# A change to a kernel

A Trainium2 kernel in Tile for eight cores. Each change is traced through the code before it is run; then its result is given, and at the end why.

## The inputs

From the reference program:

~~~python
kernel_name = 'mk_adaln_d1_jaxref_r4_08ee38'
~~~

The reference program's inputs, by name, type and shape, before any split over the cores:

~~~text
L0_attn_x: bfloat16 [4, 1024, 256]
L0_attn_wq: bfloat16 [256, 256]
L0_attn_bq: bfloat16 [256]
L0_attn_wk: bfloat16 [256, 256]
L0_attn_bk: bfloat16 [256]
L0_attn_wv: bfloat16 [256, 256]
L0_attn_bv: bfloat16 [256]
L0_attn_wg: bfloat16 [256, 256]
L0_attn_bg: bfloat16 [256]
L0_attn_wo: bfloat16 [256, 256]
L0_attn_bo: bfloat16 [256]
L0_attn_wd: bfloat16 [16, 256]
L0_attn_bd: bfloat16 [16]
L0_attn_gamma: bfloat16 [256]
L0_attn_beta: bfloat16 [256]
L0_ffn_norm_weight: bfloat16 [256]
L0_ffn_router_w: bfloat16 [8, 256]
L0_ffn_sw1: bfloat16 [256, 1024]
L0_ffn_sb1: bfloat16 [1024]
L0_ffn_sw2: bfloat16 [1024, 256]
L0_ffn_sb2: bfloat16 [256]
L0_ffn_ew1: bfloat16 [8, 256, 1024]
L0_ffn_eb1: bfloat16 [8, 1024]
L0_ffn_ew2: bfloat16 [8, 1024, 256]
L0_ffn_eb2: bfloat16 [8, 256]
L0_c: bfloat16 [4, 256]
L0_wmod: bfloat16 [256, 1536]
~~~

## The kernel

This version passes the check below.

~~~python
import math
from contextlib import ExitStack
import ml_dtypes
import numpy as np
import concourse.bass as bass
import concourse.tile as tile
from concourse import mybir
from concourse.replica_groups import get_cc_xor_peer_info
from concourse.kernels.custom_comms.mesh import tile_mesh_allgather_device
F32 = mybir.dt.float32
BF = mybir.dt.bfloat16
I32 = mybir.dt.int32
U32 = mybir.dt.uint32
ACTF = mybir.ActivationFunctionType
ALU = mybir.AluOpType
AX = mybir.AxisListType
GROUPS = [list(range(8))]
BATCH = ("core_a", "core_b")
L_MIN = 1e-30
L_MAX = 1e30
ALPHA = 0.95
def input_shard_spec():
    d = {"L0_c": (BATCH, None), "L0_attn_x": (BATCH, None, None)}
    for n in ("wq", "wk", "wv", "wg", "wd"):
        d["L0_attn_" + n] = ("hbm", None)
    for n in ("bq", "bk", "bv", "bg", "bd", "gamma", "beta"):
        d["L0_attn_" + n] = ("hbm",)
    return d
def _tables():
    p = np.arange(128)
    pad = np.zeros((128, 2, 2, 4, 32), np.float32)
    blk = np.zeros((128, 4), np.float32)
    for g in range(2):
        for j in range(4):
            for d in range(16):
                f = 16 * (4 * g + j)
                pad[f + d, g, 0, j, d] = 1.0
                if d % 2 == 0:
                    pad[f + d + 1, g, 1, j, d] = -1.0
                else:
                    pad[f + d - 1, g, 1, j, d] = 1.0
    kone = np.zeros((128, 1), np.float32)
    cos = np.zeros((4, 32, 1024))
    sin = np.zeros((4, 32, 1024))
    inv = 1.0 / 10000.0 ** (np.arange(0, 16, 2) / 16.0)
    ang = np.arange(1024)[None, :] * np.concatenate([inv, inv])[:, None]
    cos[:, 0:16] = np.cos(ang)
    sin[:, 0:16] = np.sin(ang)
    cos[:, 16:18] = 1.0
    losel = np.zeros((128, 1), np.float32)
    for j in range(4):
        blk[32 * j:32 * j + 16, j] = 1.0
        kone[32 * j + 16:32 * j + 18] = 1.0
    rope = np.concatenate([cos.reshape(128, 1024), sin.reshape(128, 1024)], 1).astype(ml_dtypes.bfloat16)
    small = np.concatenate([np.eye(128), np.ones((128, 128)), pad.reshape(128, -1), blk], 1).astype(ml_dtypes.bfloat16)
    dlt = (p[:, None] + 128 * np.arange(7)[None, :]).astype(np.float32)
    dpos4 = 4.0 * np.maximum(p[:, None] - p[None, :], 0)
    f32t = np.concatenate(
        [dlt, (128.0 - p)[:, None], kone, np.tile(np.arange(8.0), (128, 1)), dpos4, np.ones((128, 128)) / 16384.0], 1
    ).astype(np.float32)
    krow = (np.arange(1024)[None, :] - p[:, None]).astype(np.float32)
    return rope, small, f32t, krow
def kernel(tc, ins, outs):
    nc = tc.nc
    g_ = lambda n: ins["L0_" + n]
    out = outs[0]
    V, A, G, T = nc.vector, nc.scalar, nc.gpsimd, nc.tensor
    rope_np, small_np, f32_np, krow_np = _tables()
    rope_d = nc.inline_tensor(rope_np, name="tab_rope")
    small_d = nc.inline_tensor(small_np, name="tab_small")
    f32_d = nc.inline_tensor(f32_np, name="tab_f32")
    krow_d = nc.inline_tensor(krow_np, name="tab_krow")
    with (
        tc.tile_pool(name="const", bufs=1) as cp,
        tc.tile_pool(name="wts", bufs=1) as wp,
        tc.tile_pool(name="work", bufs=2) as sp,
        tc.tile_pool(name="psS", bufs=2, space=bass.MemoryType.PSUM) as psS,
        tc.tile_pool(name="psO", bufs=2, space=bass.MemoryType.PSUM) as psO,
        tc.tile_pool(name="psG", bufs=2, space=bass.MemoryType.PSUM) as psG,
        ExitStack() as stack,
    ):
        def gen(name, dtype=F32):
            return psG.tile([128, 512 if dtype == F32 else 1024], dtype, name=name, tag="gen")
        def big(name, dtype=F32):
            return psS.tile([128, 1024 if dtype == F32 else 2048], dtype, name=name, tag="S")
        pid = nc.sync.partition_id()
        par = pid & 1
        attn_scope = tc.tile_pool(name="attn", bufs=1)
        ap = attn_scope.__enter__()
        setup = tc.tile_pool(name="setup", bufs=1)
        up = setup.__enter__()
        xf = g_("attn_x")
        xt = up.tile([128, 8, 256], BF, name="xt")
        small = cp.tile([128, small_np.shape[1]], BF, name="small")
        f32t = cp.tile([128, f32_np.shape[1]], F32, name="f32t")
        ropet = ap.tile([128, 2, 1024], BF, name="ropet")
        wl = [up.tile([128, 256], BF, name=f"wl{i}") for i in range(4)]
        wmodA = up.tile([128, 2, 512], BF, name="wmodA")
        wmodB = up.tile([128, 2, 1024], BF, name="wmodB")
        cT = up.tile([128, 2], BF, name="cT")
        bqk = up.tile([128, 2], BF, name="bqk")
        wdl = up.tile([8, 256], BF, name="wdl")
        brow = ap.tile([128, 2, 128], BF, name="brow")
        bdr = up.tile([128, 8], BF, name="bdr")
        gbr = ap.tile([128, 2, 128], BF, name="gbr")
        def bcast(ap1d, n):
            return ap1d.unsqueeze(0).to_broadcast([n, ap1d.shape[0]])
        xflat = xf[:, :, :].rearrange("b t e -> (b t) e")
        for i in range(4):
            nc.sync.dma_start(out=xt[:, 2 * i:2 * i + 2, :], in_=xflat[256 * i:256 * i + 256, :].rearrange("(t p) e -> p t e", p=128))
        A.dma_start(out=small[:], in_=small_d[:, :])
        A.dma_start(out=wl[0][:], in_=g_("attn_wq")[:, :])
        A.dma_start(out=wl[1][:], in_=g_("attn_wk")[:, :])
        A.dma_start(out=cT[:], in_=g_("c")[:, :].rearrange("o (k p) -> p (o k)", p=128))
        A.dma_start(out=wmodA[:], in_=g_("wmod")[:, 0:512].rearrange("(k p) n -> p k n", p=128))
        for i, n in enumerate(("bq", "bk")):
            A.dma_start(out=bqk[:, i:i + 1], in_=g_("attn_" + n)[:].unsqueeze(1))
        nc.sync.dma_start(out=f32t[:], in_=f32_d[:, :])
        nc.sync.dma_start(out=ropet[:], in_=rope_d[:, :].rearrange("p (s t) -> p s t", s=2))
        nc.sync.dma_start(out=wl[2][:], in_=g_("attn_wv")[:, :])
        nc.sync.dma_start(out=wl[3][:], in_=g_("attn_wg")[:, :])
        nc.sync.dma_start(out=wdl[:], in_=g_("attn_wd")[:, :])
        nc.sync.dma_start(out=bdr[:], in_=bcast(g_("attn_bd")[:], 128))
        nc.sync.dma_start(out=brow[:, 0, :], in_=bcast(g_("attn_bv")[:], 128))
        nc.sync.dma_start(out=brow[:, 1, :], in_=bcast(g_("attn_bg")[:], 128))
        nc.sync.dma_start(out=wmodB[:], in_=g_("wmod")[:, 512:1536].rearrange("(k p) n -> p k n", p=128))
        nc.sync.dma_start(out=gbr[:, 0, :], in_=bcast(g_("attn_gamma")[:], 128))
        nc.sync.dma_start(out=gbr[:, 1, :], in_=bcast(g_("attn_beta")[:], 128))
        xo = cp.tile([128, 4, 256], BF, name="xo")
        nc.sync.dma_start(out=xo[:], in_=xflat[bass.ds(par * 512, 512), :].rearrange("(t p) e -> p t e", p=128))
        wol = cp.tile([128, 2, 2, 128], BF, name="wol")
        wo_v = g_("attn_wo")[:, :].rearrange("(t p) e -> p t e", p=128)
        for gg in range(2):
            off = par * 128 if gg == 0 else (1 - par) * 128
            nc.sync.dma_start(out=wol[:, :, gg, :], in_=wo_v[:, :, bass.ds(off, 128)])
        rwl = cp.tile([8, 256], BF, name="rwl")
        nc.sync.dma_start(out=rwl[:], in_=g_("ffn_router_w")[:, :])
        b1l = cp.tile([72, 128], BF, name="b1l")
        nc.sync.dma_start(out=b1l[0:64, :], in_=g_("ffn_eb1")[:, :].rearrange("e (j p) -> (e j) p", p=128))
        nc.sync.dma_start(out=b1l[64:72, :], in_=g_("ffn_sb1")[:].rearrange("(j p) -> j p", p=128))
        b2l = cp.tile([9, 256], BF, name="b2l")
        nc.sync.dma_start(out=b2l[0:8, :], in_=g_("ffn_eb2")[:, :])
        nc.sync.dma_start(out=b2l[8:9, :], in_=g_("ffn_sb2")[:].unsqueeze(0))
        nw = cp.tile([128, 256], BF, name="nw")
        nc.sync.dma_start(out=nw[:], in_=bcast(g_("ffn_norm_weight")[:], 128))
        bo = cp.tile([128, 256], BF, name="bo")
        nc.sync.dma_start(out=bo[:], in_=bcast(g_("attn_bo")[:], 128))
        w1 = wp.tile([128, 9, 2, 1024], BF, name="w1")
        w2 = wp.tile([128, 9, 8, 256], BF, name="w2")
        for e in [8] + list(range(8)):
            s1 = g_("ffn_sw1")[:, :] if e == 8 else g_("ffn_ew1")[e, :, :]
            s2 = g_("ffn_sw2")[:, :] if e == 8 else g_("ffn_ew2")[e, :, :]
            nc.sync.dma_start(out=w1[:, e, :, :], in_=s1.rearrange("(k p) n -> p k n", p=128))
            nc.sync.dma_start(out=w2[:, e, :, :], in_=s2.rearrange("(k p) n -> p k n", p=128))
        ident = small[:, 0:128]
        ones_bf = small[:, 128:256]
        pad = small[:, 256:768]
        blk = small[:, 768:772]
        dlt = f32t[:, 0:7]
        d128 = f32t[:, 7:8]
        kone = f32t[:, 8:9]
        iota8 = f32t[:, 9:17]
        dpos4 = f32t[:, 17:145]
        onesN = f32t[:, 145:273]
        A.preload_act_table_set("natural_log_exp_and_others")
        cst = cp.tile([128, 8], F32, name="cst")
        for j, v in enumerate((1e-5, 1e-8, -5.0 * math.log(2.0), 1e-30, 1.0)):
            V.memset(cst[:, j:j + 1], v)
        EPS5, EPS8, B5LN2, TINY, ONE = (cst[:, j:j + 1] for j in range(5))
        kTm = [[ap.tile([128, 1024], BF, name=f"kTm{g}{j}") for j in range(4)] for g in range(2)]
        qaug = [ap.tile([128, 8, 4, 32], BF, name=f"qaug{g}") for g in range(2)]
        v1 = ap.tile([128, 8, 8, 17], BF, name="v1")
        for j in range(4):
            V.memset(kTm[0][j][:], 0.0)
        V.memset(qaug[0][:], 0.0)
        G.memset(v1[:, :, :, 16:17], 1.0)
        for j in range(4):
            G.memset(kTm[1][j][:], 0.0)
        G.memset(qaug[1][:], 0.0)
        def rsqrt_act(dst, src, eps, n, scale=1.0, tag="rs"):
            t = sp.tile([128, n], F32, name=tag, tag=tag)
            A.activation(t[:], src, ACTF.Ln, bias=eps, scale=scale)
            A.activation(dst, t[:], ACTF.Exp, scale=-0.5)
        def sigmoid_act(dst, src, n, tag):
            t = sp.tile([128, n], F32, name=tag, tag=tag)
            V.tensor_scalar(t[:], src, -1.0, 40.0, ALU.mult, ALU.min)
            A.activation(t[:], t[:], ACTF.Exp)
            A.activation(t[:], t[:], ACTF.Ln, bias=ONE)
            A.activation(dst, t[:], ACTF.Exp, scale=-1.0)
        sg = up.tile([128, 2], F32, name="sg")
        sigmoid_act(sg[:], cT[:], 2, "sgc")
        scT = up.tile([128, 2], BF, name="scT")
        V.tensor_tensor(scT[:], cT[:], sg[:], ALU.mult)
        scB = up.tile([128, 2, 128], BF, name="scB")
        V.tensor_copy(scB[:], scT[:].unsqueeze(2).to_broadcast([128, 2, 128]))
        WT = [ap.tile([128, 2, 512], BF, name=f"WT{i}") for i in range(2)]
        def make_WT(i):
            for k in range(2):
                pw = gen("pw")
                T.matmul(pw[:], wl[i][:, 128 * k:128 * k + 128], pad, start=True, stop=True)
                A.activation(WT[i][:, k, :], pw[:], ACTF.Copy)
        make_WT(0)
        pm = gen("pm")
        for ch in range(4):
            for k in range(2):
                T.matmul(pm[:, ch:ch + 1], wmodA[:, k, 128 * ch:128 * ch + 128], scT[:, k:k + 1], start=(ch == 0 and k == 0), stop=(k == 1), skip_group_check=True)
        for i in range(4):
            T.matmul(pm[:, 8 + 2 * i:10 + 2 * i], pad[:, 128 * i:128 * i + 128], bqk[:], start=False, stop=True, skip_group_check=True)
        sac = cp.tile([128, 4], F32, name="sac")
        V.tensor_copy(sac[:, 0:2], pm[:, 0:2])
        V.tensor_scalar(sac[:, 2:4], pm[:, 2:4], 1.0, None, ALU.add)
        bcol = cp.tile([128, 4, 2], F32, name="bcol")
        V.tensor_copy(bcol[:].rearrange("p a b -> p (a b)"), pm[:, 8:16])
        for g in range(2):
            V.tensor_tensor(bcol[:, 2 * g, 1:2], bcol[:, 2 * g, 1:2], kone, ALU.add)
        pv = gen("pv", BF)
        for k in range(2):
            for i in range(2):
                T.transpose(pv[:, 256 * k + 128 * i:256 * k + 128 * i + 128], wl[2 + i][:, 128 * k:128 * k + 128], ident)
            T.transpose(pv[:, 512 + 8 * k:520 + 8 * k], wdl[:, 128 * k:128 * k + 128], ident[0:8, 0:8])
        WvgT = ap.tile([128, 2, 256], BF, name="WvgT")
        V.tensor_copy(WvgT[:].rearrange("p k n -> p (k n)"), pv[:, 0:512])
        wdT = up.tile([128, 2, 8], BF, name="wdT")
        V.tensor_copy(wdT[:].rearrange("p k n -> p (k n)"), pv[:, 512:528])
        xh = up.tile([128, 8, 256], BF, name="xh")
        stt = up.tile([128, 8, 6], F32, name="stt")
        mv = up.tile([128, 8, 2], F32, name="mv")
        rstd = up.tile([128, 8], F32, name="rstd")
        hT = ap.tile([128, 2, 1024], BF, name="hT")
        for hf in range(2):
            for t in range(4 * hf, 4 * hf + 4):
                V.bn_stats(stt[:, t, :], xt[:, t, :])
            for t in range(4 * hf, 4 * hf + 4):
                V.bn_aggr(mv[:, t, :], stt[:, t, :])
            rsqrt_act(rstd[:, 4 * hf:4 * hf + 4], mv[:, 4 * hf:4 * hf + 4, 1], EPS5, 4, tag="rs1")
        make_WT(1)
        for hf in range(2):
            for t in range(4 * hf, 4 * hf + 4):
                V.tensor_scalar(xh[:, t, :], xt[:, t, :], mv[:, t, 0:1], rstd[:, t:t + 1], ALU.subtract, ALU.mult)
            for k in range(2):
                px = gen("px", BF)
                for t in range(4):
                    T.transpose(px[:, 128 * t:128 * t + 128], xh[:, 4 * hf + t, 128 * k:128 * k + 128], ident)
                dst = hT[:, k, 512 * hf:512 * hf + 512]
                if k == 0:
                    A.activation(dst, px[:, 0:512], ACTF.Identity, scale=sac[:, 2 + k:3 + k], bias=sac[:, k:k + 1])
                else:
                    V.tensor_scalar(dst, px[:, 0:512], sac[:, 2 + k:3 + k], sac[:, k:k + 1], ALU.mult, ALU.add)
        QT = [ap.tile([128, 1024], BF, name=f"QT{g}") for g in range(2)]
        QTa = [ap.tile([128, 1024], BF, name=f"QTa{g}") for g in range(2)]
        nm = [ap.tile([128, 8, 4], F32, name=f"nm{g}") for g in range(2)]
        ksq = [ap.tile([128, 2], F32, name=f"ksq{g}") for g in range(2)]
        def proj_half(g, i, hf, fast):
            sl = slice(512 * hf, 512 * hf + 512)
            pp = big("pp") if fast else None
            pps = [pp[:, 0:512], pp[:, 512:1024]] if fast else [gen("pp0")[:], gen("pp1")[:]]
            for r in range(2):
                for k in range(2):
                    T.matmul(pps[r], WT[i][:, k, 256 * g + 128 * r:256 * g + 128 * r + 128], hT[:, k, sl], start=(k == 0), stop=(k == 1))
            t1 = sp.tile([128, 512], BF, name="t1", tag="t1")
            t2 = sp.tile([128, 512], BF, name="t2", tag="t2")
            if fast:
                t0 = sp.tile([128, 512], BF, name="t0", tag="t0")
                A.activation(t0[:], pps[0], ACTF.Identity, bias=bcol[:, 2 * g, i:i + 1])
                V.scalar_tensor_tensor(t2[:], pps[1], bcol[:, 2 * g + 1, i:i + 1], ropet[:, 1, sl], ALU.add, ALU.mult)
                (V if i == 0 else G).tensor_tensor(t1[:], t0[:], ropet[:, 0, sl], ALU.mult)
            else:
                V.scalar_tensor_tensor(t1[:], pps[0], bcol[:, 2 * g, i:i + 1], ropet[:, 0, sl], ALU.add, ALU.mult)
                V.scalar_tensor_tensor(t2[:], pps[1], bcol[:, 2 * g + 1, i:i + 1], ropet[:, 1, sl], ALU.add, ALU.mult)
            if i == 0:
                V.tensor_tensor(QT[g][:, sl], t1[:], t2[:], ALU.add)
            else:
                for j in range(4):
                    r = slice(32 * j, 32 * j + 32)
                    eng = G if fast and j > 0 else V
                    eng.tensor_tensor(kTm[g][j][r, sl], t1[r, :], t2[r, :], ALU.add)
                junk = sp.tile([128, 512], BF, name="junk", tag="junk", bufs=1)
                src = t0 if fast else t1
                if fast:
                    A.activation(junk[:], src[:], ACTF.Square, accum_out=ksq[g][:, hf:hf + 1])
                else:
                    V.scalar_tensor_tensor(junk[:], src[:], 1.0, src[:], ALU.mult, ALU.mult, accum_out=ksq[g][:, hf:hf + 1])
        pn2s = [None, None]
        def q_norm(g):
            q2 = sp.tile([128, 1024], BF, name="q2", tag="q2", bufs=1)
            V.tensor_tensor(q2[:], QT[g][:], QT[g][:], ALU.mult)
            kb = sp.tile([128, 128], BF, name="kb", tag="kb")
            ks1 = sp.tile([128, 1], F32, name="ks1", tag="ks1")
            V.tensor_tensor(ks1[:], ksq[g][:, 0:1], ksq[g][:, 1:2], ALU.add)
            V.tensor_copy(kb[:], ks1[:].to_broadcast([128, 128]))
            pn2 = gen("pn2")
            for t in range(8):
                T.matmul(pn2[:, 4 * t:4 * t + 4], q2[:, 128 * t:128 * t + 128], blk, start=(t == 0), stop=True, skip_group_check=True)
            T.matmul(pn2[:, 32:36], kb[:], blk, start=False, stop=True, skip_group_check=True)
            k2 = sp.tile([128, 4], F32, name="k2", tag="k2")
            V.tensor_copy(k2[:], pn2[:, 32:36])
            pr = sp.tile([128, 8, 4], F32, name="pr", tag="pr")
            V.tensor_tensor(pr[:], pn2[:, 0:32].rearrange("p (t j) -> p t j", j=4), k2[:].unsqueeze(1).to_broadcast([128, 8, 4]), ALU.mult)
            A.activation(pr[:], pr[:], ACTF.Ln, bias=TINY, scale=1.0 / 1024.0)
            A.activation(pr[:], pr[:], ACTF.Exp, scale=0.5)
            V.tensor_scalar(nm[g][:], pr[:], -ALPHA, None, ALU.mult)
        def q_shift(g):
            qa = qaug[g]
            V.tensor_copy(qa[:, :, :, 16], nm[g][:])
            V.tensor_tensor(qa[:, :, :, 17], nm[g][:], qa[:, :, :, 16], ALU.subtract)
            pq = gen("pq", BF)
            for t in range(8):
                T.transpose(pq[:, 128 * t:128 * t + 128], qa[:, t, :, :].rearrange("p j c -> p (j c)"), ident)
            V.tensor_tensor(QTa[g][:], QT[g][:], pq[:], ALU.add)
        for hf in range(2):
            proj_half(0, 0, hf, True)
        for hf in range(2):
            proj_half(0, 1, hf, True)
        def v_half(hf):
            pvv = gen("pvv")
            for t4 in range(4):
                for k in range(2):
                    T.matmul(pvv[:, 128 * t4:128 * t4 + 128], hT[:, k, 512 * hf + 128 * t4:512 * hf + 128 * t4 + 128], WvgT[:, k, 0:128], start=(k == 0), stop=(k == 1), skip_group_check=True)
            V.tensor_tensor(
                v1[:, 4 * hf:4 * hf + 4, :, 0:16],
                pvv[:].rearrange("p (t h c) -> p t h c", t=4, c=16),
                brow[:, 0, :].rearrange("p (h c) -> p h c", c=16).unsqueeze(1).to_broadcast([128, 4, 8, 16]),
                ALU.add,
            )
        q_norm(0)
        q_shift(0)
        phx = gen("phx")
        for k in range(2):
            for t in range(8):
                T.matmul(phx[:, k:k + 1], xh[:, t, 128 * k:128 * k + 128], ones_bf[:, 0:1], start=(t == 0 and k == 0), stop=(t == 7), skip_group_check=True)
        hm = up.tile([128, 2], F32, name="hm")
        V.scalar_tensor_tensor(hm[:], phx[:, 0:2], 1.0 / 1024.0, sac[:, 2:4], ALU.mult, ALU.mult)
        hmb = up.tile([128, 2, 128], BF, name="hmb")
        V.tensor_tensor(hm[:], hm[:], sac[:, 0:2], ALU.add)
        V.tensor_copy(hmb[:], hm[:].unsqueeze(2).to_broadcast([128, 2, 128]))
        pz = gen("pz")
        for k in range(2):
            T.matmul(pz[:, 0:8], hmb[:, k, :], wdT[:, k, :], start=(k == 0), stop=(k == 1))
        z = up.tile([128, 8], F32, name="z")
        V.tensor_tensor(z[:], pz[:, 0:8], bdr[:], ALU.add)
        pd = up.tile([128, 8], F32, name="pd")
        sigmoid_act(pd[:], z[:], 8, "sgz")
        A.activation(pd[:], pd[:], ACTF.Exp, scale=-8.0 * math.log(2.0), bias=B5LN2)
        ld = ap.tile([128, 8], F32, name="ld")
        A.activation(ld[:], pd[:], ACTF.Ln, scale=-1.0, bias=ONE)
        Dh = ap.tile([128, 8, 128], BF, name="Dh")
        for h in range(8):
            (V if h == 0 else G).tensor_scalar(Dh[:, h, :], dpos4, ld[:, h:h + 1], None, ALU.mult)
        facl = up.tile([128, 8, 8], F32, name="facl")
        V.tensor_tensor(facl[:, 0:7, :], ld[:].unsqueeze(1).to_broadcast([128, 7, 8]), dlt.unsqueeze(2).to_broadcast([128, 7, 8]), ALU.mult)
        V.tensor_scalar(facl[:, 7, :], ld[:], d128, None, ALU.mult)
        fac = ap.tile([128, 8, 8], F32, name="fac")
        A.activation(fac[:], facl[:], ACTF.Exp)
        Dq = fac[:, 7, :]
        for hf in range(2):
            v_half(hf)
        ld4 = ap.tile([128, 8], F32, name="ld4")
        V.tensor_scalar(ld4[:], ld[:], 4.0, None, ALU.mult)
        Vd = ap.tile([128, 28, 8, 17], BF, name="Vd")
        dbase = [0, 7, 13, 18, 22, 25, 27]
        def v_decay(g, d):
            n = 7 - d
            V.tensor_tensor(
                Vd[:, dbase[d]:dbase[d] + n, 4 * g:4 * g + 4, :],
                v1[:, d + 1:8, 4 * g:4 * g + 4, :],
                fac[:, d, 4 * g:4 * g + 4].unsqueeze(2).unsqueeze(1).to_broadcast([128, n, 4, 17]),
                ALU.mult,
            )
        for d in range(7):
            v_decay(0, d)
        bc = cp.tile([128, 1024], F32, name="bc")
        gabo = cp.tile([128, 256], F32, name="gabo")
        def mod_rows(ch):
            pr = gen("pmr")
            for k in range(2):
                T.matmul(pr[:], scB[:, k, :], wmodB[:, k, 512 * ch:512 * ch + 512], start=(k == 0), stop=(k == 1))
            V.tensor_copy(bc[:, 512 * ch:512 * ch + 512], pr[:])
        def mod_floor():
            G.tensor_scalar(bc[:, 512:768], bc[:, 512:768], 1.0, None, ALU.add)
            for c0 in (0, 768):
                sgn = sp.tile([128, 256], F32, name="sgn", tag="sgn", bufs=1)
                v = bc[:, c0:c0 + 256]
                G.tensor_scalar(sgn[:], v, 0.0, 2.0, ALU.is_ge, ALU.mult)
                G.tensor_scalar(sgn[:], sgn[:], -1.0, None, ALU.add)
                G.tensor_tensor(v, v, sgn[:], ALU.mult)
                G.tensor_scalar(v, v, 0.25, None, ALU.max)
                G.tensor_tensor(v, v, sgn[:], ALU.mult)
            G.tensor_tensor(gabo[:], bc[:, 0:256], bo[:], ALU.mult)
        mod_rows(0)
        mod_rows(1)
        setup.__exit__(None, None, None)
        ptp = stack.enter_context(tc.tile_pool(name="pt", bufs=4, reuse_waits="tile"))
        krow = ptp.tile([128, 1024], F32, name="krow", bufs=1)
        nc.sync.dma_start(out=krow[:], in_=krow_d[:, :])
        gt = ap.tile([128, 8, 128], BF, name="gt")
        gz = ap.tile([128, 8, 128], BF, name="gz")
        ge = ap.tile([128, 8, 128], F32, name="ge")
        def g_half(hf):
            pg = gen("pgt")
            for t4 in range(4):
                for k in range(2):
                    T.matmul(pg[:, 128 * t4:128 * t4 + 128], hT[:, k, 512 * hf + 128 * t4:512 * hf + 128 * t4 + 128], WvgT[:, k, 128:256], start=(k == 0), stop=(k == 1), skip_group_check=True)
            V.tensor_tensor(gz[:, 4 * hf:4 * hf + 4, :], pg[:].rearrange("p (t c) -> p t c", t=4), brow[:, 1, :].unsqueeze(1).to_broadcast([128, 4, 128]), ALU.add)
            e = ge[:, 4 * hf:4 * hf + 4, :]
            V.tensor_scalar(e, gz[:, 4 * hf:4 * hf + 4, :], -1.0, 40.0, ALU.mult, ALU.min)
        def g_exp():
            A.activation(ge[:], ge[:], ACTF.Exp)
        def g_add():
            V.tensor_scalar(ge[:], ge[:], 1.0, None, ALU.add)
        def g_rec(t):
            V.reciprocal(ge[:, t, :], ge[:, t, :])
        def g_mul():
            G.tensor_tensor(gt[:], gz[:], ge[:], ALU.mult)
        woT = cp.tile([128, 2, 256], BF, name="woT")
        rwT = cp.tile([128, 2, 8], BF, name="rwT")
        b1c = cp.tile([128, 72], F32, name="b1c")
        xb = cp.tile([128, 4, 256], F32, name="xb")
        def consts_a():
            pwo = gen("pwo", BF)
            for gg in range(2):
                for mo in range(2):
                    T.transpose(pwo[:, 256 * gg + 128 * mo:256 * gg + 128 * mo + 128], wol[:, mo, gg, :], ident)
                T.transpose(pwo[:, 512 + 8 * gg:520 + 8 * gg], rwl[:, 128 * gg:128 * gg + 128], ident[0:8, 0:8])
            for gg in range(2):
                V.tensor_tensor(woT[:, gg, :], pwo[:, 256 * gg:256 * gg + 256], bc[:, 0:256], ALU.mult)
            V.tensor_copy(rwT[:].rearrange("p k n -> p (k n)"), pwo[:, 512:528])
        def consts_b():
            pb1 = gen("pb1", BF)
            T.transpose(pb1[:, 0:72], b1l[:], ident[0:72, 0:72])
            V.tensor_copy(b1c[:], pb1[:, 0:72])
            for t in range(4):
                G.tensor_tensor(xb[:, t, :], xo[:, t, :], gabo[:], ALU.add)
        pay = ap.tile([128, 8, 128], BF, name="pay")
        rcv = cp.tile([128, 2, 4, 128], BF, name="rcv")
        lG = ap.tile([128, 8, 8], F32, name="lG")
        def scores(h, kt):
            g, j = h // 4, h % 4
            ps = big("ps")
            for hf in range(2):
                diag = kt // 4 == hf
                T.matmul(ps[:, 512 * hf:512 * hf + 512], kTm[g][j][:, 128 * kt:128 * kt + 128], QTa[g][:, 512 * hf:512 * hf + 512], start=True, stop=not diag, skip_group_check=True)
                if diag:
                    T.matmul(ps[:, 128 * kt:128 * kt + 128], ident, Dh[:, h, :], start=False, stop=True, skip_group_check=True)
            return ps
        def expo(ps):
            P = ptp.tile([128, 1024], BF, name="P", tag="P")
            A.activation(P[:], ps[:], ACTF.Exp, scale=0.25)
            return P
        def new_og(slow):
            return (psG if slow else psO).tile([128, 2, 8, 17], F32, name="og", tag="gen" if slow else "og")
        def weigh(h, kt, P, og):
            for qt in range(8):
                if qt >= kt:
                    rhs, f = v1[:, kt, h, :], 0
                else:
                    rhs, f = Vd[:, dbase[kt - qt - 1] + qt, h, :], 1
                T.matmul(og[:, f, qt, :], P[:, 128 * qt:128 * qt + 128], rhs, start=(kt == 0 and qt == 0), stop=(kt == 7), skip_group_check=True)
        def attn_slow(h):
            og = new_og(True)
            for kt in range(8):
                weigh(h, kt, expo(scores(h, kt)), og)
            return og
        def finish_head(h, og):
            g, j = h // 4, h % 4
            o = sp.tile([128, 8, 17], F32, name="o", tag="o")
            V.tensor_copy(o[:], og[:, 0, :, :])
            V.scalar_tensor_tensor(o[:, 0:7, :], og[:, 1, 0:7, :], Dq[:, h:h + 1], o[:, 0:7, :], ALU.mult, ALU.add)
            V.tensor_scalar(lG[:, h, :], o[:, :, 16], 1e-36, None, ALU.max)
            rl = sp.tile([128, 8], F32, name="rl", tag="rl")
            V.reciprocal(rl[:], lG[:, h, :])
            on = sp.tile([128, 8, 16], F32, name="on", tag="on")
            sq = sp.tile([128, 8, 16], F32, name="sq", tag="sq")
            s2 = sp.tile([128, 2], F32, name="s2", tag="s2")
            V.tensor_tensor(on[:], o[:, :, 0:16], rl[:].unsqueeze(2).to_broadcast([128, 8, 16]), ALU.mult)
            V.tensor_reduce(s2[:, 0:1], on[:], AX.XY, ALU.add)
            onf = on[:].rearrange("p t c -> p (t c)")
            V.scalar_tensor_tensor(sq[:].rearrange("p t c -> p (t c)"), onf, 1.0, onf, ALU.mult, ALU.mult, accum_out=s2[:, 1:2])
            pg = gen("pg")
            T.matmul(pg[:, 0:2], onesN, s2[:], start=True, stop=True)
            mg = sp.tile([128, 2], F32, name="mg", tag="mg")
            V.tensor_copy(mg[:], pg[:, 0:2])
            vr = sp.tile([128, 1], F32, name="vr", tag="vr")
            V.tensor_tensor(vr[:], mg[:, 0:1], mg[:, 0:1], ALU.mult)
            V.tensor_tensor(vr[:], mg[:, 1:2], vr[:], ALU.subtract)
            V.tensor_scalar(vr[:], vr[:], 0.0, None, ALU.max)
            yield
            rg = sp.tile([128, 1], F32, name="rg", tag="rg")
            rsqrt_act(rg[:], vr[:], EPS5, 1, tag="rs2")
            ag = sp.tile([128, 16], F32, name="ag", tag="ag")
            c0 = 16 * h
            V.tensor_scalar(ag[:], gbr[:, 0, c0:c0 + 16], rg[:, 0:1], None, ALU.mult)
            V.scalar_tensor_tensor(on[:], on[:], mg[:, 0:1], ag[:].unsqueeze(1).to_broadcast([128, 8, 16]), ALU.subtract, ALU.mult)
            V.tensor_tensor(on[:], on[:], gbr[:, 1, c0:c0 + 16].unsqueeze(1).to_broadcast([128, 8, 16]), ALU.add)
            V.tensor_tensor(pay[:, :, c0:c0 + 16], on[:], gt[:, :, c0:c0 + 16], ALU.mult)
        def true_max(h):
            g, j = h // 4, h % 4
            dmx = sp.tile([128, 8], F32, name="dmx", tag="dmx", bufs=1)
            for qt in range(8):
                ps = big("ps")
                for hf in range(2):
                    T.matmul(ps[:, 512 * hf:512 * hf + 512], QTa[g][:, 128 * qt:128 * qt + 128], kTm[g][j][:, 512 * hf:512 * hf + 512], start=True, stop=True)
                sc = sp.tile([128, 1024], F32, name="scs", tag="scs", bufs=1)
                V.tensor_scalar(sc[:], krow[:], -128.0 * qt, 0.0, ALU.add, ALU.max)
                V.scalar_tensor_tensor(sc[:], sc[:], ld4[:, h:h + 1], ps[:], ALU.mult, ALU.add)
                V.tensor_reduce(dmx[:, qt:qt + 1], sc[:], AX.X, ALU.max)
            V.tensor_tensor(nm[g][:, :, j], nm[g][:, :, j], dmx[:], ALU.subtract)
        def guard():
            lf = lG[:].rearrange("p j t -> p (j t)")
            ok = sp.tile([128, 64], F32, name="ok", tag="ok", bufs=1)
            okc = sp.tile([128, 1], F32, name="okc", tag="okc", bufs=1)
            V.tensor_scalar(ok[:], lf, L_MIN, None, ALU.is_ge)
            V.scalar_tensor_tensor(ok[:], lf, L_MAX, ok[:], ALU.is_le, ALU.mult, accum_out=okc[:])
            badb = sp.tile([128, 1], BF, name="badb", tag="badb", bufs=1)
            V.tensor_scalar(badb[:], okc[:], -1.0, 64.0, ALU.mult, ALU.add)
            pf = gen("pf")
            T.matmul(pf[0:1, 0:1], badb[:], ones_bf[:, 0:1], start=True, stop=True)
            fl = sp.tile([1, 1], I32, name="fl", tag="fl")
            V.tensor_copy(fl[:], pf[0:1, 0:1])
            return fl
        def redo(fl):
            fv = nc.values_load(fl[0:1, 0:1], min_val=0, max_val=8192)
            with tc.If(fv > 0):
                for h in range(8):
                    true_max(h)
                for g in range(2):
                    q_shift(g)
                for h in range(8):
                    for _ in finish_head(h, attn_slow(h)):
                        pass
        def exchange():
            with tc.collective(replica_groups=GROUPS, shared_outs=[rcv[:]], sems=1, alternate_barrier_sems=True) as cc:
                (recv,) = cc.sems
                for arm in tc.SwitchCoreId([mybir.EngineType.Pool], n=128):
                    p = arm.logical % 2
                    peer = get_cc_xor_peer_info(arm.logical, 1, node_id_4=arm.node_id_4)
                    cc.remote_dma(rcv[:, 1], pay[:, 4 - 4 * p:8 - 4 * p, :], remote_sem=recv, pid=peer.peer_pid, routing_id=peer.peer_routing_id, dma_engine_mask=peer.peer_dma_mask)
                    cc.remote_dma(rcv[:, 0], pay[:, 4 * p:4 * p + 4, :], remote_sem=recv, pid=arm.pa.pnc, routing_id=arm.pa.rid, dma_engine_mask=peer.peer_dma_mask)
                cc.wait_inc(recv, 32, acquire=[rcv[:]])
        bg = []
        bg += [lambda hf=hf: g_half(hf) for hf in range(2)]
        bg += [g_exp, g_add]
        bg += [lambda t=t: g_rec(t) for t in range(8)]
        bg += [g_mul]
        bg += [lambda hf=hf: proj_half(1, 1, hf, False) for hf in range(2)]
        bg += [lambda hf=hf: proj_half(1, 0, hf, False) for hf in range(2)]
        bg += [lambda: q_norm(1), lambda: q_shift(1)]
        bg += [lambda d=d: v_decay(1, d) for d in range(7)]
        bg += [mod_floor, consts_a, consts_b]
        its = [(h, kt) for h in range(8) for kt in range(8)]
        ps = scores(*its[0])
        og, fin = None, None
        for n, (h, kt) in enumerate(its):
            P = expo(ps)
            if n + 1 < len(its):
                ps = scores(*its[n + 1])
            if kt == 0:
                og = new_og(False)
            weigh(h, kt, P, og)
            if kt in (1, 4) and fin is not None:
                if next(fin, 1) == 1:
                    fin = None
            elif bg:
                bg.pop(0)()
                if h == 0:
                    bg.pop(0)()
            if kt == 7:
                fin = finish_head(h, og)
        next(fin)
        fl = guard()
        next(fin, None)
        redo(fl)
        exchange()
        stack.close()
        attn_scope.__exit__(None, None, None)
        fp = stack.enter_context(tc.tile_pool(name="ffn", bufs=2, reuse_waits="tile"))
        ffn_tiles = {}
        def post_tile(t):
            pt = gen("pt", BF)
            aT = fp.tile([128, 2, 128], BF, name="aT", tag="aT")
            for gg in range(2):
                T.transpose(pt[:, 128 * gg:128 * gg + 128], rcv[:, gg, t, :], ident)
            V.tensor_copy(aT[:].rearrange("p k n -> p (k n)"), pt[:, 0:256])
            po = gen("po")
            for gg in range(2):
                T.matmul(po[:, 0:256], aT[:, gg, :], woT[:, gg, :], start=(gg == 0), stop=(gg == 1))
            x2 = cp.tile([128, 256], F32, name=f"x2{t}")
            V.tensor_tensor(x2[:], po[:, 0:256], xb[:, t, :], ALU.add)
            s6 = sp.tile([128, 6], F32, name="s6", tag="s6")
            mv2 = sp.tile([128, 2], F32, name="mv2", tag="mv2")
            V.bn_stats(s6[:], x2[:])
            V.bn_aggr(mv2[:], s6[:])
            r2 = sp.tile([128, 1], F32, name="r2", tag="r2")
            rsqrt_act(r2[:], mv2[:, 1:2], EPS5, 1, tag="rs3")
            h2 = fp.tile([128, 256], F32, name="h2", tag="h2")
            V.scalar_tensor_tensor(h2[:], x2[:], mv2[:, 0:1], bc[:, 512:768], ALU.subtract, ALU.mult)
            V.scalar_tensor_tensor(h2[:], h2[:], r2[:, 0:1], bc[:, 256:512], ALU.mult, ALU.add)
            hs = fp.tile([128, 256], F32, name="hs", tag="hs")
            ss = sp.tile([128, 1], F32, name="ss", tag="ss")
            A.activation(hs[:], h2[:], ACTF.Square, accum_out=ss[:])
            r3 = sp.tile([128, 1], F32, name="r3", tag="r3")
            rsqrt_act(r3[:], ss[:], EPS8, 1, scale=1.0 / 256.0, tag="rs4")
            nb = fp.tile([128, 256], BF, name="nb", tag="nb")
            V.scalar_tensor_tensor(nb[:], h2[:], r3[:, 0:1], nw[:], ALU.mult, ALU.mult)
            return x2, nb
        nTs, combs, cbTs = [], [], []
        x2s = []
        def pre_half(hf):
            nT = cp.tile([128, 2, 256], BF, name=f"nT{hf}")
            pn = gen("pn", BF)
            for tt in range(2):
                x2, nb = post_tile(2 * hf + tt)
                x2s.append(x2)
                for k in range(2):
                    T.transpose(pn[:, 256 * k + 128 * tt:256 * k + 128 * tt + 128], nb[:, 128 * k:128 * k + 128], ident)
            V.tensor_copy(nT[:].rearrange("p k n -> p (k n)"), pn[:, 0:512])
            nTs.append(nT)
            return nT
        def route(hf):
            nT = nTs[hf]
            comb = cp.tile([128, 2, 9], F32, name=f"comb{hf}")
            cbT = cp.tile([9, 256], BF, name=f"cbT{hf}")
            pl = gen("pl")
            for tt in range(2):
                for k in range(2):
                    T.matmul(pl[:, 8 * tt:8 * tt + 8], nT[:, k, 128 * tt:128 * tt + 128], rwT[:, k, :], start=(tt == 0 and k == 0), stop=(k == 1), skip_group_check=True)
            pr = sp.tile([128, 16], F32, name="prb", tag="prb")
            sigmoid_act(pr[:], pl[:, 0:16], 16, "sgr")
            V.memset(comb[:, :, 8:9], 1.0)
            for tt in range(2):
                p8 = pr[:, 8 * tt:8 * tt + 8]
                v8 = sp.tile([128, 8], F32, name="v8", tag="v8")
                V.max(v8[:], p8)
                ix = sp.tile([128, 8], U32, name="ix", tag="ix")
                V.max_index(ix[:], v8[:], p8)
                ixf = sp.tile([128, 2], F32, name="ixf", tag="ixf")
                V.tensor_copy(ixf[:], ix[:, 0:2])
                den = sp.tile([128, 1], F32, name="den", tag="den")
                V.scalar_tensor_tensor(den[:], v8[:, 0:1], 1e-6, v8[:, 1:2], ALU.add, ALU.add)
                V.reciprocal(den[:], den[:])
                w12 = sp.tile([128, 2], F32, name="w12", tag="w12")
                V.tensor_scalar(w12[:], v8[:, 0:2], den[:, 0:1], None, ALU.mult)
                m1 = sp.tile([128, 8], F32, name="m1", tag="m1")
                V.tensor_scalar(m1[:], iota8, ixf[:, 0:1], w12[:, 0:1], ALU.is_equal, ALU.mult)
                V.tensor_scalar(comb[:, tt, 0:8], iota8, ixf[:, 1:2], w12[:, 1:2], ALU.is_equal, ALU.mult)
                V.tensor_tensor(comb[:, tt, 0:8], comb[:, tt, 0:8], m1[:], ALU.add)
            combb = sp.tile([128, 2, 9], BF, name="combb", tag="combb")
            V.tensor_copy(combb[:], comb[:])
            pct = gen("pct", BF)
            for tt in range(2):
                T.transpose(pct[0:9, 128 * tt:128 * tt + 128], combb[:, tt, :], ident)
            V.tensor_copy(cbT[:], pct[0:9, 0:256])
            combs.append(comb)
            cbTs.append(cbT)
        accs = {}
        def expert(hf, e):
            nT, comb = nTs[hf], combs[hf]
            hh = fp.tile([128, 8, 256], BF, name="hh", tag="hh", bufs=2)
            for q in range(2):
                ph = big("ph")
                for j4 in range(4):
                    jj = q * 4 + j4
                    for k in range(2):
                        T.matmul(ph[:, 256 * j4:256 * j4 + 256], w1[:, e, k, 128 * jj:128 * jj + 128], nT[:, k, :], start=(k == 0), stop=(k == 1), skip_group_check=True)
                for j4 in range(4):
                    jj = q * 4 + j4
                    src, dst, b = ph[:, 256 * j4:256 * j4 + 256], hh[:, jj, :], b1c[:, 8 * e + jj:8 * e + jj + 1]
                    if j4 < 2:
                        A.activation(dst, src, ACTF.Relu, bias=b)
                    else:
                        V.tensor_scalar(dst, src, b, 0.0, ALU.add, ALU.max)
            for tt in range(2):
                py = psO.tile([128, 256], F32, name="py", tag="og")
                for jj in range(8):
                    T.matmul(py[:], hh[:, jj, 128 * tt:128 * tt + 128], w2[:, e, jj, :], start=(jj == 0), stop=(jj == 7 and e != 8))
                if e == 8:
                    T.matmul(py[:], cbTs[hf][:, 128 * tt:128 * tt + 128], b2l[:], start=False, stop=True)
                    acc = fp.tile([128, 256], F32, name="acc", tag="acc", bufs=4)
                    accs[hf, tt] = acc
                    V.tensor_copy(acc[:], py[:])
                else:
                    acc = accs[hf, tt]
                    V.scalar_tensor_tensor(acc[:], py[:], comb[:, tt, e:e + 1], acc[:], ALU.mult, ALU.add)
        out_v = out[:, :, :].rearrange("b n f -> (b n) f").rearrange("(r h t p) f -> h p r t f", r=8, h=2, p=128)
        def finish_half(hf):
            ob = fp.tile([128, 2, 256], BF, name="ob", tag="ob")
            for tt in range(2):
                acc = accs[hf, tt]
                V.tensor_tensor(acc[:], acc[:], bc[:, 768:1024], ALU.mult)
                V.tensor_tensor(ob[:, tt, :], acc[:], x2s[2 * hf + tt][:], ALU.add)
            ev = fp.tile([128, 8, 2, 256], BF, name=f"ev", tag="ev", bufs=2)
            tile_mesh_allgather_device(tc, ev[:].rearrange("p r t f -> p r (t f)"), ob[:].rearrange("p t f -> p (t f)"), "R p f -> S p R f", replica_groups=GROUPS)
            for r in range(8):
                nc.sync.dma_start(out=out_v[hf, :, r], in_=ev[:, r])
        pre_half(0)
        route(0)
        expert(0, 8)
        pre_half(1)
        for e in range(8):
            expert(0, e)
            if e == 0:
                route(1)
        finish_half(0)
        for e in [8] + list(range(8)):
            expert(1, e)
        finish_half(1)
~~~

## The check

Each version is built for the chip and then run in the instruction-level simulator with its race detector on. The run must end, and the outputs must be finite and agree with the reference within bounds. A version can fail by a data race, a semaphore race, a deadlock, NaN or inf, wrong values, a read of memory that it has not written, or a refusal by the build. The simulator fills memory that was never written with NaN and refuses most reads of bytes that still belong to an earlier tile. Tile gives a tile its slot at its first write; tiles of one tag take their slots in the order in which the code first writes them, while other ready work may be reordered; a deadlock over slots is found when the kernel is built. The race detector takes semaphore waits and drains, with what follows from them, as order. Queue order serves between TensorE's matmuls and transposes, except in the row-tile case below; on another engine it does not order a compute instruction's write after an earlier compute instruction's read, whatever the distance. It also counts as data races, when nothing orders them, two engines on one PSUM bank and 32-partition quadrant, reads included; two matmuls from different row tiles of one tiling mode into one bank and quadrant; and two Pool instructions in which different Q7 cores both read or both write the same 16 partitions, the cores being counted from each operand's start partition. A wait on an engine's compute instruction covers its earlier compute instructions. Most reads of SBUF or PSUM bytes last written under another tensor's name are refused, padding included.

## Change 1, to the kernel above

~~~diff
--- before.py
+++ after.py
@@ -106,15 +106,16 @@
         def bcast(ap1d, n):
             return ap1d.unsqueeze(0).to_broadcast([n, ap1d.shape[0]])
         xflat = xf[:, :, :].rearrange("b t e -> (b t) e")
+        A.preload_act_table_set("natural_log_exp_and_others")
         for i in range(4):
             nc.sync.dma_start(out=xt[:, 2 * i:2 * i + 2, :], in_=xflat[256 * i:256 * i + 256, :].rearrange("(t p) e -> p t e", p=128))
+        A.dma_start(out=cT[:], in_=g_("c")[:, :].rearrange("o (k p) -> p (o k)", p=128))
+        A.dma_start(out=wl[0][:], in_=g_("attn_wq")[:, :])
         A.dma_start(out=small[:], in_=small_d[:, :])
-        A.dma_start(out=wl[0][:], in_=g_("attn_wq")[:, :])
         A.dma_start(out=wl[1][:], in_=g_("attn_wk")[:, :])
-        A.dma_start(out=cT[:], in_=g_("c")[:, :].rearrange("o (k p) -> p (o k)", p=128))
-        A.dma_start(out=wmodA[:], in_=g_("wmod")[:, 0:512].rearrange("(k p) n -> p k n", p=128))
+        nc.sync.dma_start(out=wmodA[:], in_=g_("wmod")[:, 0:512].rearrange("(k p) n -> p k n", p=128))
         for i, n in enumerate(("bq", "bk")):
-            A.dma_start(out=bqk[:, i:i + 1], in_=g_("attn_" + n)[:].unsqueeze(1))
+            nc.sync.dma_start(out=bqk[:, i:i + 1], in_=g_("attn_" + n)[:].unsqueeze(1))
         nc.sync.dma_start(out=f32t[:], in_=f32_d[:, :])
         nc.sync.dma_start(out=ropet[:], in_=rope_d[:, :].rearrange("p (s t) -> p s t", s=2))
         nc.sync.dma_start(out=wl[2][:], in_=g_("attn_wv")[:, :])
@@ -162,7 +163,6 @@
         iota8 = f32t[:, 9:17]
         dpos4 = f32t[:, 17:145]
         onesN = f32t[:, 145:273]
-        A.preload_act_table_set("natural_log_exp_and_others")
         cst = cp.tile([128, 8], F32, name="cst")
         for j, v in enumerate((1e-5, 1e-8, -5.0 * math.log(2.0), 1e-30, 1.0)):
             V.memset(cst[:, j:j + 1], v)
@@ -187,19 +187,35 @@
             A.activation(t[:], t[:], ACTF.Exp)
             A.activation(t[:], t[:], ACTF.Ln, bias=ONE)
             A.activation(dst, t[:], ACTF.Exp, scale=-1.0)
-        sg = up.tile([128, 2], F32, name="sg")
-        sigmoid_act(sg[:], cT[:], 2, "sgc")
-        scT = up.tile([128, 2], BF, name="scT")
-        V.tensor_tensor(scT[:], cT[:], sg[:], ALU.mult)
-        scB = up.tile([128, 2, 128], BF, name="scB")
-        V.tensor_copy(scB[:], scT[:].unsqueeze(2).to_broadcast([128, 2, 128]))
         WT = [ap.tile([128, 2, 512], BF, name=f"WT{i}") for i in range(2)]
         def make_WT(i):
             for k in range(2):
                 pw = gen("pw")
                 T.matmul(pw[:], wl[i][:, 128 * k:128 * k + 128], pad, start=True, stop=True)
                 A.activation(WT[i][:, k, :], pw[:], ACTF.Copy)
+        xh = up.tile([128, 8, 256], BF, name="xh")
+        stt = up.tile([128, 8, 6], F32, name="stt")
+        mv = up.tile([128, 8, 2], F32, name="mv")
+        rstd = up.tile([128, 8], F32, name="rstd")
+        hT = ap.tile([128, 2, 1024], BF, name="hT")
+        sg = up.tile([128, 2], F32, name="sg")
+        sigmoid_act(sg[:], cT[:], 2, "sgc")
+        def stats(hf):
+            for t in range(4 * hf, 4 * hf + 4):
+                V.bn_stats(stt[:, t, :], xt[:, t, :])
+            for t in range(4 * hf, 4 * hf + 4):
+                V.bn_aggr(mv[:, t, :], stt[:, t, :])
+        def stats_r(hf):
+            rsqrt_act(rstd[:, 4 * hf:4 * hf + 4], mv[:, 4 * hf:4 * hf + 4, 1], EPS5, 4, tag="rs1")
+        stats(0)
+        stats_r(0)
+        scT = up.tile([128, 2], BF, name="scT")
+        V.tensor_tensor(scT[:], cT[:], sg[:], ALU.mult)
+        scB = up.tile([128, 2, 128], BF, name="scB")
+        V.tensor_copy(scB[:], scT[:].unsqueeze(2).to_broadcast([128, 2, 128]))
         make_WT(0)
+        stats(1)
+        stats_r(1)
         pm = gen("pm")
         for ch in range(4):
             for k in range(2):
@@ -222,17 +238,6 @@
         V.tensor_copy(WvgT[:].rearrange("p k n -> p (k n)"), pv[:, 0:512])
         wdT = up.tile([128, 2, 8], BF, name="wdT")
         V.tensor_copy(wdT[:].rearrange("p k n -> p (k n)"), pv[:, 512:528])
-        xh = up.tile([128, 8, 256], BF, name="xh")
-        stt = up.tile([128, 8, 6], F32, name="stt")
-        mv = up.tile([128, 8, 2], F32, name="mv")
-        rstd = up.tile([128, 8], F32, name="rstd")
-        hT = ap.tile([128, 2, 1024], BF, name="hT")
-        for hf in range(2):
-            for t in range(4 * hf, 4 * hf + 4):
-                V.bn_stats(stt[:, t, :], xt[:, t, :])
-            for t in range(4 * hf, 4 * hf + 4):
-                V.bn_aggr(mv[:, t, :], stt[:, t, :])
-            rsqrt_act(rstd[:, 4 * hf:4 * hf + 4], mv[:, 4 * hf:4 * hf + 4, 1], EPS5, 4, tag="rs1")
         make_WT(1)
         for hf in range(2):
             for t in range(4 * hf, 4 * hf + 4):
@@ -263,7 +268,7 @@
                 t0 = sp.tile([128, 512], BF, name="t0", tag="t0")
                 A.activation(t0[:], pps[0], ACTF.Identity, bias=bcol[:, 2 * g, i:i + 1])
                 V.scalar_tensor_tensor(t2[:], pps[1], bcol[:, 2 * g + 1, i:i + 1], ropet[:, 1, sl], ALU.add, ALU.mult)
-                (V if i == 0 else G).tensor_tensor(t1[:], t0[:], ropet[:, 0, sl], ALU.mult)
+                V.tensor_tensor(t1[:], t0[:], ropet[:, 0, sl], ALU.mult)
             else:
                 V.scalar_tensor_tensor(t1[:], pps[0], bcol[:, 2 * g, i:i + 1], ropet[:, 0, sl], ALU.add, ALU.mult)
                 V.scalar_tensor_tensor(t2[:], pps[1], bcol[:, 2 * g + 1, i:i + 1], ropet[:, 1, sl], ALU.add, ALU.mult)
@@ -272,7 +277,7 @@
             else:
                 for j in range(4):
                     r = slice(32 * j, 32 * j + 32)
-                    eng = G if fast and j > 0 else V
+                    eng = G if j > 0 else V
                     eng.tensor_tensor(kTm[g][j][r, sl], t1[r, :], t2[r, :], ALU.add)
                 junk = sp.tile([128, 512], BF, name="junk", tag="junk", bufs=1)
                 src = t0 if fast else t1
@@ -307,10 +312,32 @@
             for t in range(8):
                 T.transpose(pq[:, 128 * t:128 * t + 128], qa[:, t, :, :].rearrange("p j c -> p (j c)"), ident)
             V.tensor_tensor(QTa[g][:], QT[g][:], pq[:], ALU.add)
+        phx = gen("phx")
+        for k in range(2):
+            for t in range(8):
+                T.matmul(phx[:, k:k + 1], xh[:, t, 128 * k:128 * k + 128], ones_bf[:, 0:1], start=(t == 0 and k == 0), stop=(t == 7), skip_group_check=True)
+        hm = up.tile([128, 2], F32, name="hm")
+        V.scalar_tensor_tensor(hm[:], phx[:, 0:2], 1.0 / 1024.0, sac[:, 2:4], ALU.mult, ALU.mult)
+        hmb = up.tile([128, 2, 128], BF, name="hmb")
+        V.tensor_tensor(hm[:], hm[:], sac[:, 0:2], ALU.add)
+        V.tensor_copy(hmb[:], hm[:].unsqueeze(2).to_broadcast([128, 2, 128]))
         for hf in range(2):
             proj_half(0, 0, hf, True)
+        pz = gen("pz")
+        for k in range(2):
+            T.matmul(pz[:, 0:8], hmb[:, k, :], wdT[:, k, :], start=(k == 0), stop=(k == 1))
+        z = up.tile([128, 8], F32, name="z")
+        V.tensor_tensor(z[:], pz[:, 0:8], bdr[:], ALU.add)
+        pd = up.tile([128, 8], F32, name="pd")
+        sigmoid_act(pd[:], z[:], 8, "sgz")
+        A.activation(pd[:], pd[:], ACTF.Exp, scale=-8.0 * math.log(2.0), bias=B5LN2)
+        ld = ap.tile([128, 8], F32, name="ld")
+        A.activation(ld[:], pd[:], ACTF.Ln, scale=-1.0, bias=ONE)
         for hf in range(2):
             proj_half(0, 1, hf, True)
+        Dh = ap.tile([128, 8, 128], BF, name="Dh")
+        for h in range(8):
+            (V if h == 0 else G).tensor_scalar(Dh[:, h, :], dpos4, ld[:, h:h + 1], None, ALU.mult)
         def v_half(hf):
             pvv = gen("pvv")
             for t4 in range(4):
@@ -324,28 +351,6 @@
             )
         q_norm(0)
         q_shift(0)
-        phx = gen("phx")
-        for k in range(2):
-            for t in range(8):
-                T.matmul(phx[:, k:k + 1], xh[:, t, 128 * k:128 * k + 128], ones_bf[:, 0:1], start=(t == 0 and k == 0), stop=(t == 7), skip_group_check=True)
-        hm = up.tile([128, 2], F32, name="hm")
-        V.scalar_tensor_tensor(hm[:], phx[:, 0:2], 1.0 / 1024.0, sac[:, 2:4], ALU.mult, ALU.mult)
-        hmb = up.tile([128, 2, 128], BF, name="hmb")
-        V.tensor_tensor(hm[:], hm[:], sac[:, 0:2], ALU.add)
-        V.tensor_copy(hmb[:], hm[:].unsqueeze(2).to_broadcast([128, 2, 128]))
-        pz = gen("pz")
-        for k in range(2):
-            T.matmul(pz[:, 0:8], hmb[:, k, :], wdT[:, k, :], start=(k == 0), stop=(k == 1))
-        z = up.tile([128, 8], F32, name="z")
-        V.tensor_tensor(z[:], pz[:, 0:8], bdr[:], ALU.add)
-        pd = up.tile([128, 8], F32, name="pd")
-        sigmoid_act(pd[:], z[:], 8, "sgz")
-        A.activation(pd[:], pd[:], ACTF.Exp, scale=-8.0 * math.log(2.0), bias=B5LN2)
-        ld = ap.tile([128, 8], F32, name="ld")
-        A.activation(ld[:], pd[:], ACTF.Ln, scale=-1.0, bias=ONE)
-        Dh = ap.tile([128, 8, 128], BF, name="Dh")
-        for h in range(8):
-            (V if h == 0 else G).tensor_scalar(Dh[:, h, :], dpos4, ld[:, h:h + 1], None, ALU.mult)
         facl = up.tile([128, 8, 8], F32, name="facl")
         V.tensor_tensor(facl[:, 0:7, :], ld[:].unsqueeze(1).to_broadcast([128, 7, 8]), dlt.unsqueeze(2).to_broadcast([128, 7, 8]), ALU.mult)
         V.tensor_scalar(facl[:, 7, :], ld[:], d128, None, ALU.mult)
@@ -460,7 +465,7 @@
             for kt in range(8):
                 weigh(h, kt, expo(scores(h, kt)), og)
             return og
-        def finish_head(h, og):
+        def finish_head(h, og, slow=False):
             g, j = h // 4, h % 4
             o = sp.tile([128, 8, 17], F32, name="o", tag="o")
             V.tensor_copy(o[:], og[:, 0, :, :])
@@ -491,7 +496,10 @@
             V.tensor_scalar(ag[:], gbr[:, 0, c0:c0 + 16], rg[:, 0:1], None, ALU.mult)
             V.scalar_tensor_tensor(on[:], on[:], mg[:, 0:1], ag[:].unsqueeze(1).to_broadcast([128, 8, 16]), ALU.subtract, ALU.mult)
             V.tensor_tensor(on[:], on[:], gbr[:, 1, c0:c0 + 16].unsqueeze(1).to_broadcast([128, 8, 16]), ALU.add)
-            V.tensor_tensor(pay[:, :, c0:c0 + 16], on[:], gt[:, :, c0:c0 + 16], ALU.mult)
+            if h < 4 and not slow:
+                V.tensor_copy(pay[:, :, c0:c0 + 16], on[:])
+            else:
+                V.tensor_tensor(pay[:, :, c0:c0 + 16], on[:], gt[:, :, c0:c0 + 16], ALU.mult)
         def true_max(h):
             g, j = h // 4, h % 4
             dmx = sp.tile([128, 8], F32, name="dmx", tag="dmx", bufs=1)
@@ -525,7 +533,7 @@
                 for g in range(2):
                     q_shift(g)
                 for h in range(8):
-                    for _ in finish_head(h, attn_slow(h)):
+                    for _ in finish_head(h, attn_slow(h), True):
                         pass
         def exchange():
             with tc.collective(replica_groups=GROUPS, shared_outs=[rcv[:]], sems=1, alternate_barrier_sems=True) as cc:
@@ -536,16 +544,16 @@
                     cc.remote_dma(rcv[:, 1], pay[:, 4 - 4 * p:8 - 4 * p, :], remote_sem=recv, pid=peer.peer_pid, routing_id=peer.peer_routing_id, dma_engine_mask=peer.peer_dma_mask)
                     cc.remote_dma(rcv[:, 0], pay[:, 4 * p:4 * p + 4, :], remote_sem=recv, pid=arm.pa.pnc, routing_id=arm.pa.rid, dma_engine_mask=peer.peer_dma_mask)
                 cc.wait_inc(recv, 32, acquire=[rcv[:]])
-        bg = []
-        bg += [lambda hf=hf: g_half(hf) for hf in range(2)]
-        bg += [g_exp, g_add]
-        bg += [lambda t=t: g_rec(t) for t in range(8)]
-        bg += [g_mul]
-        bg += [lambda hf=hf: proj_half(1, 1, hf, False) for hf in range(2)]
-        bg += [lambda hf=hf: proj_half(1, 0, hf, False) for hf in range(2)]
-        bg += [lambda: q_norm(1), lambda: q_shift(1)]
-        bg += [lambda d=d: v_decay(1, d) for d in range(7)]
-        bg += [mod_floor, consts_a, consts_b]
+        def gate_early():
+            G.tensor_tensor(pay[:, :, 0:64], pay[:, :, 0:64], gt[:, :, 0:64], ALU.mult)
+        vd = [lambda d=d: v_decay(1, d) for d in range(7)]
+        pj = lambda i, hf: (lambda: proj_half(1, i, hf, False))
+        idle = lambda: None
+        bg = [idle, mod_floor, pj(1, 0), idle, vd[0], pj(1, 1), idle, vd[1], idle, pj(0, 0), vd[2], vd[3], idle, pj(0, 1), vd[4], vd[5], lambda: q_norm(1), vd[6], lambda: q_shift(1)]
+        bg += [lambda: g_half(0), idle, lambda: g_half(1), g_exp, g_add]
+        for t in range(8):
+            bg += [lambda t=t: g_rec(t)]
+        bg += [consts_a, g_mul, consts_b]
         its = [(h, kt) for h in range(8) for kt in range(8)]
         ps = scores(*its[0])
         og, fin = None, None
@@ -561,8 +569,8 @@
                     fin = None
             elif bg:
                 bg.pop(0)()
-                if h == 0:
-                    bg.pop(0)()
+            if (h, kt) == (5, 0):
+                gate_early()
             if kt == 7:
                 fin = finish_head(h, og)
         next(fin)
~~~

### Trace

1. The hunks, in order.
   - (a) `A.preload_act_table_set` moves ahead of the loads. The Scalar-queue loads are reordered, and `wmodA` and `bqk` move to `nc.sync`.
   - (b) `xh`, `stt`, `mv`, `rstd`, `hT` are declared earlier. `stats`/`stats_r` run before and after `make_WT(0)`, and `scT`/`scB` come after `stats_r(0)`. Tags: `sgc`, `rs1`, `gen`.
   - (c) Fast `t1` is always made on V. `kTm` adds for j > 0 always go to G, so `kTm[1][1..3]` are now written by G.
   - (d) `phx`, `hm`, `pz`, `ld`, `Dh` move up around the fast projections. Tags: `gen`, `sgz`.
   - (e) `finish_head` gains `slow`. Heads 0 to 3 write `pay` ungated, and `redo` passes True.
   - (f) `gate_early` multiplies `pay[:, :, 0:64]` by `gt` on G at `(h, kt) == (5, 0)`.
   - (g) `bg` is rebuilt in a new order, and the second pop for head 0 is gone.

2. Hunk (a). Does any consumer lose its load? `cT`, `wl[0]`, `small`, `wl[1]`, `wmodA` and `bqk` are each still loaded whole, before their first use in the text. `bqk` is filled by two column loads. The preload touches no tile. Each load is a plain copy from a queue that already issued plain copies, and Tile places the semaphores. Closed.

3. Hunk (b). `stats_r(0)` reads `EPS5`, a column of `cst` filled by the memset loop above it. `stats(0)` writes `stt[:, 0:4]` then `mv[:, 0:4]`, and `stats(1)` does 4 to 7. `rstd` columns 0:4 and 4:8 are complete before the `xh` loop. `sg` is written before `V.tensor_tensor(scT[:], cT[:], sg[:], ALU.mult)`. Tag `rs1` has two buffers and two uses. Tag `sgc` has one use. Nothing is read early.

4. Hunk (c), G adds on `kTm[1][j]`. `G.memset(kTm[1][j][:], 0.0)` starts at partition 0, while the add starts at 32j, so different Q7 cores write the same 16 partitions. Does anything order the two? The GPSIMD page of the Trainium skill warns that consecutive Pool instructions are no barrier between cores, so a wait is needed.
   - Tiles of tag `t1` (two buffers) come in the order (0,0,0), (0,0,1), (0,1,0), (0,1,1), (1,1,0).
   - The V write of `t1` for (1,1,0) takes the slot of (0,1,0), which the G adds on `kTm[0][1..3]` read. V must therefore wait on those Pool adds.
   - The memsets are ready at the start and stand before those adds on Pool, and a wait on an engine's compute instruction covers its earlier compute instructions.
   - The G add for (1,1,0) then waits on V for `t1`.
   The chain memset → Pool add → V → Pool add is complete. The adds for j = 1, 2, 3 write different tiles and read disjoint rows of `t1` and `t2`. All operands are in SBUF, so Pool may take them. Closed.

5. Hunk (d). `phx` reads `xh`, finished by the loop above. `hm` reads `sac`, written after `pm`. `pz` reads `hmb` and `wdT`, both written. `z` reads `bdr`. `ld` is made before the `Dh` loop. `gen` slots: `phx` is released by the first `hm` instruction, and `pz` by `z`. The fast projections between them use tag `S`, so they hold no `gen` slot. No cycle.

6. Hunk (e). The generator yields once. For head 3, `fin` is created at (3,7). `next` at (4,1) returns None, and `next` at (4,4) returns 1, having written `pay[:, :, 48:64]`. All of `pay[:, :, 0:64]` is thus written by (4,4), before (5,0). In `redo` the heads are gated directly by `gt`, with no later gate, which is consistent.

7. Hunks (f) and (g): is `gt` written before `gate_early` reads it? The only writer is `g_mul`: `G.tensor_tensor(gt[:], gz[:], ge[:], ALU.mult)`. Positions in `bg`:
   - 1 idle, 2 mod_floor, 3 pj(1,0), 4 idle, 5 vd0, 6 pj(1,1), 7 idle, 8 vd1, 9 idle, 10 pj(0,0), 11 vd2, 12 vd3, 13 idle, 14 pj(0,1), 15 vd4, 16 vd5, 17 q_norm, 18 vd6, 19 q_shift;
   - 20 g_half(0), 21 idle, 22 g_half(1), 23 g_exp, 24 g_add;
   - 25 to 32 the eight g_rec;
   - 33 consts_a, 34 g_mul, 35 consts_b.

8. Pops by head. In head 0 `fin` is None, so all eight iterations pop: items 1 to 8. From head 1 on, kt 1 and kt 4 go to `fin`, so six pops per head: head 1 takes 9 to 14, head 2 takes 15 to 20, head 3 takes 21 to 26, head 4 takes 27 to 32 (kt 0, 2, 3, 5, 6, 7). At (5,0) item 33 is popped, which is `consts_a`. Then `if (h, kt) == (5, 0): gate_early()` runs. Step (5,1) goes to `fin`, and item 34, `g_mul`, is popped only at (5,2).

9. Does another line write `gt` earlier? `gt` is a tile of `ap`, declared after `setup` closes, with no memset and no other assignment. Its other readers are the gated `pay` lines, whose first is head 4 at (5,4), after `g_mul`. So `gate_early` reads `gt[:, :, 0:64]` in program order ahead of its first write. Tile takes dependences from traced order, so `g_mul` becomes a later write that must follow this read. No schedule respecting that puts the gate values there first. A tile gets its slot at its first write, so at this read `gt` has none.

10. The rest of the `bg` order. `q_shift(1)` is item 19 at (2,6), before `scores(4, 0)` is traced at (3,7). `vd6` is item 18, before head 4. `proj_half(1, 0, 1)` at item 14 precedes `q_norm(1)` at 17. `mod_floor` precedes `consts_a` and `consts_b`. `consts_b` at (5,3) precedes the FFN. All 35 items are consumed. These are sound.

11. Weighing. The Pool overlap in step 4 is ordered by the `t1` slot wait. The certain fault is step 8: `gate_early` precedes `g_mul` by one queue entry, on every core and schedule. The forecast is a read of a tile never written. If that read were let through, NaN in half of `pay` would follow, so NaN is the second reading, behind the unwritten read itself.

Verdict before the run: it reads memory that it has not written, or goes out of bounds (chance of passing: 3 in 100).

### Result

The version read memory that it had not written, or went out of bounds.

~~~text
concourse.bass_interp.WorkerFailure: Worker process crashed during simulation: 1 (exit code 1), 2 (exit code 1), 3 (exit code 1), 4 (exit code 1), 5 (exit code 1), 6 (exit code 1), 7 (exit code 1), 8 (exit code 1)
Worker 1 raised RuntimeError: Attempt to read data for sbuf tensor gt_535 (id: 101) accessed memory that's uninitialized
(The other workers' errors are in this exception's `raised`, and on stderr.)
~~~

## Trying a fix

Step 8 found this fault: `gt_535` in the message of worker 1 is the tile `gt`, which `gate_early` reads at (5,0), while `g_mul`, item 34, is popped only at (5,2). The repair has to place `g_mul` in item 33, popped just before the gate.

~~~diff
--- before.py
+++ after.py
@@ -554,5 +554,5 @@
         for t in range(8):
             bg += [lambda t=t: g_rec(t)]
-        bg += [consts_a, g_mul, consts_b]
+        bg += [g_mul, consts_a, consts_b]
         its = [(h, kt) for h in range(8) for kt in range(8)]
         ps = scores(*its[0])
~~~

`g_mul` now writes the whole of `gt` at (5,0), after the last `g_rec` at (4,7), and `gate_early` follows in the same iteration. `consts_a` moves to (5,2), still after `mod_floor` and before the FFN, and its `gen` tile is released by its own Vector reads. The list stays at 35 items. What remains is a fault hidden until now, such as the Pool adds into `kTm[1]`, whose order the `t1` slot wait supplies, or a small rounding change from the late gate. Chance of passing: 88 in 100.

The patched version passed the check.

The run confirms that popping `g_mul` at (5,0), ahead of `gate_early`, cures the fault; the patched version was not run on a chip. The swap gives up nothing of the change: the gate stays at (5,0), while `g_mul` comes forward to (5,0) and `consts_a` goes back to (5,2). The try's "has to" is too strong: calling `gate_early` at (5,2), or later in the loop, would also have served. The pass does not prove the other hunks one by one, nor the `If` body of `redo`.

## Why change 1 failed

Tile takes dependences from traced order, so the multiply that stands behind the read becomes a later write and cannot supply it; the check refuses most reads of unwritten bytes, and refused this one. Before the change `g_mul` was entry 13 of `bg`, popped at (0,6) with two pops per iteration, while the first line to read `gt` came at (1,4).

A chip would be harmed (not run). `gate_early` would multiply heads 0 to 3 of `pay` by leftover SBUF bytes. Nothing repeats the product unless `redo` fires, and `exchange` sends the result.

The trace in hindsight. The forecast was right, and by the real cause. Step 8 decided it, with the entry positions of step 7; both hold on a recount. Step 9's remark that at the read `gt` "has none" of a slot does not carry the case: the build finished and the simulator refused the read. That settles step 11's choice between an unwritten read and NaN. The Pool overlap closed in step 4 also stands in the patched version, and no race was reported there.

To carry over. When an instruction is issued at a fixed iteration and its operand is produced by an entry of a work queue, count the queue's pops, allowing for the iterations that pop nothing, and check that the producer is popped before the instruction is issued. Recount after a change to the iteration, to the queue's order or to the number of pops.
